# Two relational graph layers and two GCN layers over 3125 nodes

A Trainium2 kernel in raw Bass, and a series of changes to it. Each change is traced through the code, then its result is given.

The 3125 nodes form 25 groups of 128, each split into eight windows of 16, and `t.first` holds each window's first edge tile. In `relational_layer` GpSimd gathers source rows into `ring`, VectorE builds weighted one-hot factors, TensorE multiplies them into PSUM, and ScalarE moves the results back to SBUF. Alongside this, the two relational layers build 25 adjacency slabs between them, which go to `t.A_dram` for the dense GCN layers, and keep each slab's degree column in `t.deg`. VectorE, TensorE and ScalarE walk the groups through `groups`: two unrolled, eighteen in a `Fori` over pairs, and five unrolled. Counting semaphores order the engines, with thresholds computed from the group, window or slab order; a second branch handles edges in any order.

## The inputs

The reference program's inputs, by name, type and shape:

~~~text
x: float32 [3125, 128]
src: int32 [100000]
dst: int32 [100000]
edge_type_200: int32 [100000]
edge_weight1: float32 [100000, 1]
L0_gnn_V1: float32 [8, 128, 128]
L0_gnn_comp1: float32 [200, 8]
L0_gnn_loop1: float32 [128, 128]
L0_gnn_bias1: float32 [128]
L0_gnn_V2: float32 [8, 128, 128]
L0_gnn_comp2: float32 [200, 8]
L0_gnn_loop2: float32 [128, 128]
L0_gnn_bias2: float32 [128]
L1_gnn_W1: float32 [128, 128]
L1_gnn_b1: float32 [128]
L1_gnn_W2: float32 [128, 128]
L1_gnn_b2: float32 [128]
~~~

## The kernel

This version passes the check below. Parts that the changes do not touch are left out, as marked.

~~~python
from contextlib import ExitStack
import concourse.bass as bass
import numpy as np
from concourse import mybir
ALU = mybir.AluOpType
ACT = mybir.ActivationFunctionType
AX = mybir.AxisListType
F32, F16, BF16, I32 = mybir.dt.float32, mybir.dt.float16, mybir.dt.bfloat16, mybir.dt.int32
P = 128
N, D, E, R, NB = 3125, 128, 100000, 200, 8
GROUPS = -(-N // P)
LAST_ROWS = N - (GROUPS - 1) * P
TILES = 784
RAW = 7
WIN = 16
WPG = P // WIN
WINDOWS = GROUPS * WPG
LAST_WINDOWS = -(-LAST_ROWS // WIN)
SPAN = 6
CHUNK = 16
RING = 4 * CHUNK
CHUNKS = TILES // CHUNK
SRC_BLOCKS = GROUPS
AW = SRC_BLOCKS * WIN
ET = 8
ET_CHUNKS = TILES // ET
RH = R // 2
PAD_DST = 4000
EPS = 1e-5
def after(eng, sem, value):
    if isinstance(value, int) and value <= 0:
        return
    eng.wait_ge(sem, value)
def is_group(g, number):
    return isinstance(g, int) and g == number
class Chain:
    def __init__(self, eng, sem, base=0):
        self.eng, self.sem, self.at, self.count = eng, sem, base, 0
    def link(self, ins):
        self.at, self.count = self.at + 1, self.count + 1
        ins.then_inc(self.sem, 1)
        self.eng.wait_ge(self.sem, self.at)
def semaphore(nc, t, ctx, name):
    if t.second_branch and t.numbers:
        return ctx.enter_context(nc.semaphore(name, num=t.numbers.pop()))
    made = ctx.enter_context(nc.semaphore(name))
    if t.first_branch:
        t.numbers.append(made.num)
    return made
def flat(ap):
    return ap.rearrange("p a b -> p (a b)")
def one(ap, g):
    if isinstance(g, int):
        return ap[:, g, :]
    return ap[:, bass.ds(g, 1), :].rearrange("p a b -> p (a b)")
def prepare(nc, io, t):
    x, src, dst, norm = io["x"], io["src"], io["dst"], io["edge_weight1"]
    with ExitStack() as ctx:
        sb = lambda n, s, d: ctx.enter_context(nc.sbuf_tensor("pre_" + n, s, d))
        sem = lambda n: ctx.enter_context(nc.semaphore("pre_" + n))
        raw_src, raw_dst = sb("raw_src", [P, RAW, P], I32), sb("raw_dst", [P, RAW, P], I32)
        raw_norm = sb("raw_norm", [P, RAW, P], F32)
        src_f, dst_f = sb("src_f", [P, RAW, P], F32), sb("dst_f", [P, RAW, P], F32)
        stats, mv = sb("stats", [P, GROUPS, 6], F32), sb("mv", [P, GROUPS, 2], F32)
        rstd = sb("rstd", [P, GROUPS], F32)
        t_max, t_min, tile_id = sb("t_max", [P, RAW], F32), sb("t_min", [P, RAW], F32), sb("tile_id", [P, RAW], F32)
        win_lo, ring_lo = sb("win_lo", [P, WINDOWS], F32), sb("ring_lo", [P, WINDOWS], F32)
        kk = sb("kk", [P, 8], F32)
        before = sb("before", [P, RAW, WINDOWS], BF16)
        va, vb = sb("va", [P, RAW, WINDOWS], F32), sb("vb", [P, RAW, WINDOWS], F32)
        vc = sb("vc", [P, RAW, WINDOWS], F32)
        first = sb("first", [P, WINDOWS], F32)
        r1, r2 = sb("r1", [P, WINDOWS], F32), sb("r2", [P, WINDOWS], F32)
        bad, bad2 = sb("bad", [P, 1], F32), sb("bad2", [P, 1], F32)
        pos_f = sb("pos_f", [P, WINDOWS, 8], F32)
        ones_bf = sb("ones_bf", [P, P], BF16)
        ia, ib, dst_i = sb("ia", [P, TILES], I32), sb("ib", [P, TILES], I32), sb("dst_i", [P, TILES], I32)
        fa, fb = sb("fa", [P, TILES], F32), sb("fb", [P, TILES], F32)
        comp = sb("comp", [RH, 2, 2 * NB], F32)
        rest = sb("rest", [RH, 2, 2 * NB], F32)
        ps = lambda n: ctx.enter_context(nc.psum_tensor("pre_" + n, [P, 512], F32))
        ps_src, ps_dst, ps_norm = [ps("s0"), ps("s1")], [ps("d0"), ps("d1")], [ps("n0"), ps("n1")]
        ps_first, ps_bad = ps("ps_first"), ps("ps_bad")
        pads_set, consts_set = sem("pads_set"), sem("consts_set")
        x_in, src_in, dst_in, norm_in = sem("x_in"), sem("src_in"), sem("dst_in"), sem("norm_in")
        w_in, comp_in = sem("w_in"), sem("comp_in")
# ... lines 87 to 94 left out
        def edge_loads(eng, raw, flat_dram, done):
            eng.dma_start(raw[:, 0:RAW - 1, :], flat_dram[0:full].rearrange("(c q e) -> q c e", q=P, e=P)).then_inc(done, 16)
            eng.dma_start(raw[0:rows, RAW - 1, :], flat_dram[full:full + rows * P].rearrange("(q e) -> q e", e=P)).then_inc(done, 16)
            eng.dma_start(raw[rows:rows + 1, RAW - 1, 0:tail], flat_dram[full + rows * P:E].rearrange("(q e) -> q e", q=1)).then_inc(done, 16)
# ... lines 99 to 118 left out
        def _(act):
# ... lines 120 to 124 left out
            act.wait_ge(var_ready, 1)
            nc.scalar.activation(rstd[:, :], rstd[:, :], ACT.Sqrt).then_inc(sd_ready, 1)
            act.wait_ge(ve_ln, 1)
            nc.scalar.activation(t.H[:, :, :], t.H[:, :, :], ACT.Relu).then_inc(h_ready, 1)
# ... lines 129 to 162 left out
            def turn(blocks, ps_pair, done):
                for c in range(RAW):
                    ins = m.transpose(ps_pair[c // 4][:, c % 4 * P:(c % 4 + 1) * P], blocks[:, c, :], t.ident[:, :])
                ins.then_inc(done, 1)
# ... lines 167 to 175 left out
        def _(dve):
# ... lines 177 to 184 left out
            k.link(ins)
            v.tensor_scalar(rstd[:, :], mv[:, :, 1], EPS, None, ALU.add).then_inc(var_ready, 1)
            dve.wait_ge(dst_in, 48)
            v.tensor_copy(dst_f[:, :, :], raw_dst[:, :, :]).then_inc(dstf_ready, 1)
            dve.wait_ge(sd_ready, 1)
            k.link(v.reciprocal(rstd[:, :], rstd[:, :]))
            for g in range(GROUPS):
                ins = v.tensor_scalar(t.H[:, g, :], t.X[:, g, :], mv[:, g, 0:1], rstd[:, g:g + 1], ALU.subtract, ALU.mult)
            ins.then_inc(ve_ln, 1)
            dve.wait_ge(src_in, 48)
# ... lines 195 to 206 left out
            dve.wait_ge(first_done, 1)
            k.link(v.tensor_scalar(first[:, :], ps_first[:, 0:WINDOWS], float(TILES - SPAN), None, ALU.min))
            k.link(v.tensor_tensor(vb[:, :, :], first[:, :].unsqueeze(1).to_broadcast(wide),
                                   tile_id[:, :].unsqueeze(2).to_broadcast(wide), ALU.subtract))
            k.link(v.tensor_scalar(vc[:, :, :], vb[:, :, :], 0.0, None, ALU.is_gt))
            k.link(v.scalar_tensor_tensor(out=vc[:, :, :], in0=vb[:, :, :], scalar=float(1 - SPAN), in1=vc[:, :, :],
                                          op0=ALU.is_lt, op1=ALU.add))
# ... lines 214 to 227 left out
            def column(out, pair):
                v.tensor_copy(out[:, 0:cut], pair[0][:, :])
                k.link(v.tensor_copy(out[:, cut:TILES], pair[1][:, 0:TILES - cut]))
# ... lines 231 to 254 left out
class Coefficients:
    def __init__(self, nc, io, t, ctx, name):
        self.nc, self.io, self.t = nc, io, t
        sem = lambda n: semaphore(nc, t, ctx, f"{name}_{n}")
        self.etype = ctx.enter_context(nc.sbuf_tensor(f"{name}_types", [RH, 2, ET * P], I32))
        self.onehot = ctx.enter_context(nc.sbuf_tensor(f"{name}_onehot", [RH, 2, 2, ET * P], BF16))
        self.ps = ctx.enter_context(nc.psum_tensor(f"{name}_ps", [P, 512], F32))
        self.etype_in = [sem("types_in0"), sem("types_in1")]
        self.onehot_ready, self.product_done, self.coef_ready = sem("onehot_ready"), sem("product_done"), sem("coef_ready")
    def load(self, eng, m, s):
        after(eng, self.onehot_ready, m - 1)
        count = ET * P if not isinstance(m, int) else min(ET * P, E - m * ET * P)
        rows = self.io["edge_type_200"].rearrange("(a n) -> a n", a=1)
        eng.dma_start(self.etype[:, s, 0:count], rows[:, bass.ds(m * ET * P, count)].to_broadcast([RH, count]))\
           .then_inc(self.etype_in[s], 16)
    def make_onehot(self, eng, m, half_m, s):
        after(eng, self.product_done, m - 1)
        eng.wait_ge(self.etype_in[s], (half_m + 1) * 16)
        for h in range(2):
            ins = self.nc.vector.tensor_scalar(self.onehot[:, s, h, :], self.etype[:, s, :], self.t.type_id[0:RH, h:h + 1],
                                               None, ALU.is_equal)
        ins.then_inc(self.onehot_ready, 1)
# ... lines 277 to 286 left out
    def scale(self, eng, m):
        eng.wait_ge(self.product_done, m + 1)
        for l in range(2):
            ins = self.nc.vector.tensor_tensor(self.t.coef[l][:, bass.ds(m * ET, ET), :],
                                               self.ps[:, 0:ET * 2 * NB].rearrange("p (e l b) -> p l e b", l=2, b=NB)[:, l, :, :],
                                               self.t.norm[:, bass.ds(m * ET, ET)].unsqueeze(2).to_broadcast([P, ET, NB]), ALU.mult)
        ins.then_inc(self.coef_ready, 1)
class Finish:
    def __init__(self, nc, t, ctx, name, layer):
        self.nc, self.t, self.layer = nc, t, layer
        sb = lambda n, s, d: ctx.enter_context(nc.sbuf_tensor(f"{name}_{n}", s, d))
        sem = lambda n: semaphore(nc, t, ctx, f"{name}_{n}")
# ... lines 299 to 301 left out
        self.ps_h = ctx.enter_context(nc.psum_tensor(f"{name}_ps_h", [P, 512], F32))
        self.ps_o = ctx.enter_context(nc.psum_tensor(f"{name}_ps_o", [P, 512], F32))
# ... lines 304 to 313 left out
    def hold(self, act, sem, value):
        if isinstance(value, int) and value <= 0:
            return
        act.wait_ge(sem, value)
        act.sem_inc(self.sem_passed, 1)
    def act_stage(self, act, g):
        self.hold(act, self.turned, g)
        self.nc.scalar.activation(self.h_stage[:, :], one(self.t.H, g), ACT.Copy).then_inc(self.staged, 1)
        self.hold(act, self.out_done, g)
        self.hold(act, self.turned, g + 1)
        self.nc.scalar.activation(self.hT[:, :], self.ps_h[:, 0:P], ACT.Copy).then_inc(self.hT_ready, 1)
    def pe_turn(self, pe, g):
        after(pe, self.hT_ready, g)
        pe.wait_ge(self.staged, g + 1)
        self.nc.tensor.transpose(self.ps_h[:, 0:P], self.h_stage[:, :], self.t.ident[:, :]).then_inc(self.turned, 1)
    def pe_out(self, pe, g):
        t, m = self.t, self.nc.tensor
        after(pe, self.h_new if self.layer == 0 else self.parts_ready, g)
        pe.wait_ge(self.hT_ready, g + 1)
        for b in range(NB):
            m.matmul(self.ps_o[:, 0:P], self.ZT[:, b, :], t.V[self.layer][:, b, :], start=(b == 0), stop=False)
        m.matmul(self.ps_o[:, 0:P], self.hT[:, :], t.W[self.layer][:, :], start=False, stop=False)
        m.matmul(self.ps_o[:, 0:P], t.ones[0:1, :], t.bias_row[self.layer][:, :], start=False, stop=True)\
         .then_inc(self.out_done, 1)
    def pe_turn_new(self, pe, g):
        pe.wait_ge(self.hn_ready, g + 1)
        self.nc.tensor.transpose(self.ps_h[:, P:2 * P], self.hn[:, :], self.t.ident[:, :]).then_inc(self.hn_turned, 1)
    def pe_w1(self, pe, g):
        pe.wait_ge(self.hnT_ready, g + 1)
        self.nc.tensor.matmul(self.ps_o[:, P:2 * P], self.hnT[:, :], self.t.W[2][:, :], start=True, stop=True).then_inc(self.w1_done, 1)
    def act_relu(self, act, g, rows_dram):
        self.hold(act, self.out_done, g + 1)
        self.nc.scalar.activation(one(self.t.H, g), self.ps_o[:, 0:P], ACT.Relu).then_inc(self.h_new, 1)
        self.hold(act, self.h_new, g + 1)
        act.dma_start(rows_dram[bass.ds(g * P, P), :], one(self.t.H, g)).then_inc(self.rows_out, 16)
    def act_x(self, act, g):
        self.hold(act, self.xs_ready, g + 1)
        self.nc.scalar.activation(one(self.t.X, g), self.xs[:, :], ACT.Copy).then_inc(self.xs_kept, 1)
        self.hold(act, self.var_ready, g + 1)
        self.nc.scalar.activation(self.roots[:, :], self.roots[:, :], ACT.Sqrt).then_inc(self.sd_ready, 1)
    def act_hnT(self, act, g):
        self.hold(act, self.w1_done, g)
        self.hold(act, self.hn_turned, g + 1)
        self.nc.scalar.activation(self.hnT[:, :], self.ps_h[:, P:2 * P], ACT.Copy).then_inc(self.hnT_ready, 1)
    def act_parts(self, act, g, rows_dram=None):
        t, s = self.t, self.nc.scalar
        self.hold(act, self.parts_ready, g + 1)
        s.activation(one(t.HP[0], g), self.hp[:, :], ACT.Copy).then_inc(self.parts_kept, 1)
        out = t.S[0][:, bass.ds(g, 1), :, :].rearrange("p a b c -> p (a b) c")
        s.activation(out, self.parts[:, :, :], ACT.Copy).then_inc(self.parts_kept, 1)
        if rows_dram is not None:
            self.hold(act, self.parts_kept, 2 * (g + 1))
            act.dma_start(rows_dram[bass.ds(g * P, P), :], one(t.HP[0], g)).then_inc(self.rows_out, 16)
    def dve_x(self, dve, g):
# ... lines 368 to 375 left out
        self.k.link(v.bn_aggr(self.mv[:, :], self.stats[:, :]))
        v.tensor_scalar(self.roots[:, 0:1], self.mv[:, 1:2], EPS, None, ALU.add)
        v.tensor_scalar(self.roots[:, 1:2], t.deg[:, bass.ds(g, 1)], 1.0, None, ALU.add).then_inc(self.var_ready, 1)
    def dve_norm(self, dve, g):
        t, v, k = self.t, self.nc.vector, self.k
        dve.wait_ge(self.sd_ready, g + 1)
        k.link(v.reciprocal(self.roots[:, :], self.roots[:, :]))
        v.tensor_scalar(t.dinv[:, bass.ds(g, 1)], self.roots[:, 1:2], 1.0, None, ALU.mult)
        k.link(v.tensor_scalar(self.r[:, :], self.xs[:, :], self.mv[:, 0:1], self.roots[:, 0:1], ALU.subtract, ALU.mult))
        v.tensor_scalar(self.hn[:, :], self.r[:, :], 0.0, None, ALU.max).then_inc(self.hn_ready, 1)
    def dve_parts(self, dve, g):
        t, v, k = self.t, self.nc.vector, self.k
        after(dve, self.parts_kept, 2 * g)
        dve.wait_ge(self.w1_done, g + 1)
        k.link(v.tensor_scalar(self.hp[:, :], self.ps_o[:, P:2 * P], self.roots[:, 1:2], None, ALU.mult))
        split(v, k, self.hp, self.r, self.parts, self.parts_ready)
        assert k.count == 8
def split(v, k, whole, r, parts, done):
    k.link(v.tensor_scalar(parts[:, 0, :], whole[:, :], 1.0, None, ALU.mult))
    k.link(v.tensor_tensor(r[:, :], whole[:, :], parts[:, 0, :], ALU.subtract))
    k.link(v.tensor_scalar(parts[:, 1, :], r[:, :], 1.0, None, ALU.mult))
    v.tensor_tensor(parts[:, 2, :], r[:, :], parts[:, 1, :], ALU.subtract).then_inc(done, 1)
def relational_layer(nc, io, t, layer, rows_in, rows_out):
    name = f"rel{layer}"
    with ExitStack() as ctx:
        sb = lambda n, s, d: ctx.enter_context(nc.sbuf_tensor(f"{name}_{n}", s, d))
        sem = lambda n: semaphore(nc, t, ctx, f"{name}_{n}")
        ps = lambda n: ctx.enter_context(nc.psum_tensor(f"{name}_{n}", [P, 512], F32))
        idx = [sb(f"idx{i}", [P, CHUNK], I32) for i in range(2)]
        match = [sb(f"match{i}", [P, SPAN, WIN], F32) for i in range(2)]
        C = [sb(f"C{i}", [P, SPAN, NB, WIN], F32) for i in range(2)]
        Z = [sb(f"Z{i}", [P, P], F32) for i in range(2)]
# ... lines 408 to 410 left out
        idx_ready = sem("idx_ready")
        ring_even, ring_odd = sem("ring_even"), sem("ring_odd")
        z_done, t_done = sem("z_done"), sem("t_done")
        match_ready, c_ready, z_ready, zt_ready = sem("match_ready"), sem("c_ready"), sem("z_ready"), sem("zt_ready")
        passed = sem("waits_passed")
        ring = t.ring
        M = [sb(f"M{i}", [P, SPAN, AW], BF16) for i in range(2)]
        lo = [sb(f"lo{i}", [P, SPAN, P], BF16) for i in range(2)]
        A = sb("A", [P, SRC_BLOCKS, P], F16)
        ps_a = [ps("ps_a0"), ps("ps_a1")]
        m_ready, a_done, a_kept = sem("m_ready"), sem("a_done"), sem("a_kept")
        deg_done, deg_kept, a_out = sem("deg_done"), sem("deg_kept"), sem("a_out")
        co = Coefficients(nc, io, t, ctx, name) if layer == 0 else None
        block = ctx.enter_context(nc.Block())
        AHEAD = 12
        def hold(eng, s, value):
            if isinstance(value, int) and value <= 0:
                return
            eng.wait_ge(s, value)
            eng.sem_inc(passed, 1)
        def groups(eng, body):
            for parity in range(2):
                body(0, parity)
            with eng.Fori(1, 10) as pair:
                for parity in range(2):
                    body(pair, parity)
            for g in range(20, GROUPS):
                body(g // 2, g % 2)
        def slab(pair, parity):
            g = pair * 2 + parity
            if is_group(g, GROUPS - 1):
                return None
            if layer == 0:
                return (g, pair) if parity == 0 else None
            if is_group(g, GROUPS - 4):
                return GROUPS - 1, pair + 1
            return (g + 1, pair + 1 if is_group(g, GROUPS - 3) else pair) if parity == 0 else None
        def slabs_before(pair, parity):
            more = layer == 1 and isinstance(pair, int) and pair >= (GROUPS - 3) // 2
            return pair + (parity + 1 if more else parity)
        def windows(g):
            return LAST_WINDOWS if is_group(g, GROUPS - 1) else WPG
        def chunks_next(pair, parity):
            if layer or parity == 0:
                return 0
            if isinstance(pair, int):
                return min(8, max(0, ET_CHUNKS - AHEAD - 8 * pair))
            return 8
        @block.gpsimd
        def _(pool):
            g_ = nc.gpsimd
            def chunk(c, half_c, s):
                if not isinstance(c, int) or c >= 4:
                    hold(pool, z_done, (c - 2) * 4)
                landed = (ring_even, ring_odd)[s % 2]
                hold(pool, landed, CHUNK * 16 * half_c)
                g_.tensor_copy(idx[s % 2][:, :], t.idx[:, bass.ds(c * CHUNK, CHUNK)]).then_inc(idx_ready, 1)
                hold(pool, idx_ready, c + 1)
                for i in range(CHUNK):
                    g_.indirect_dma_start(ring[:, s * CHUNK + i, :], None, rows_in,
                                          bass.IndirectOffsetOnAxis(ap=idx[s % 2][:, i:i + 1], axis=0)).then_inc(landed, 16)
            for s in range(4):
# ... lines 473 to 477 left out
        if layer == 0:
            @block.sync
            def _(sp):
                for m in range(AHEAD):
                    co.load(sp, m, m % 2)
                def group(pair, parity):
                    for i in range(chunks_next(pair, parity)):
                        co.load(sp, pair * 8 + (AHEAD + i), i % 2)
                groups(sp, group)
        @block.vector
        def _(dve):
# ... lines 489 to 495 left out
            regs = [dve.alloc_register(f"{name}_first{i}") for i in range(WPG)]
            more_regs = [dve.alloc_register(f"{name}_slab_first{i}") for i in range(WPG)] if layer == 1 else None
            def build_factors(j, bj, i, start):
                s = i % 2
                after(dve, a_done, bj - 1)
                for k in range(SPAN):
                    tile = bass.ds(start + k, 1)
                    v.tensor_scalar(M[s][:, k, :], t.iota400[:, :], t.win512[:, bass.ds(j, 1)], t.key[:, tile],
                                    ALU.add, ALU.is_equal)
                    ins = v.tensor_scalar(lo[s][:, k, :], t.iota128[:, :], t.src_lo[:, tile], None, ALU.is_equal)
                ins.then_inc(m_ready, 1)
            def match_nodes(j, i, start):
                s = i % 2
                tiles = bass.ds(start, SPAN)
                shape = [P, SPAN, WIN]
                v.scalar_tensor_tensor(out=match[s][:, :, :], in0=t.dst[:, tiles].unsqueeze(2).to_broadcast(shape),
                                       scalar=t.neg_win[:, bass.ds(j, 1)],
                                       in1=t.iota16[:, :].unsqueeze(1).to_broadcast(shape),
                                       op0=ALU.add, op1=ALU.is_equal).then_inc(match_ready, 1)
            def weigh(j, i, start):
                s, tiles = i % 2, bass.ds(start, SPAN)
                after(dve, z_done, j - 1)
                dve.wait_ge(match_ready, j + 1)
                shape = [P, SPAN, NB, WIN]
                v.tensor_tensor(C[s][:, :, :, :], match[s][:, :, :].unsqueeze(2).to_broadcast(shape),
                                t.coef[layer][:, tiles, :].unsqueeze(3).to_broadcast(shape), ALU.mult).then_inc(c_ready, 1)
            def keep_deg(g, order):
                dve.wait_ge(deg_done, order + 1)
                v.tensor_scalar(t.deg[:, bass.ds(g, 1)], fin.ps_h[:, 2 * P:2 * P + 1], 1.0, None, ALU.mult).then_inc(deg_kept, 1)
            def finish(g, pair, parity, i):
                built = slab(pair, parity)
                if i == layer and built:
                    keep_deg(*built)
                if layer == 0:
                    return
                if i == 1:
                    fin.dve_x(dve, g)
                elif i == 3:
                    fin.dve_norm(dve, g)
                elif i == 7:
                    fin.dve_parts(dve, g)
            def group(pair, parity):
                g = pair * 2 + parity
                dve.load(regs, t.first[0:1, bass.ds(g * WPG, WPG)])
                starts = [dve.snap(r, min_val=0, max_val=TILES - SPAN) for r in regs]
                built, built_starts = slab(pair, parity), starts
                if layer == 1 and built:
                    dve.load(more_regs, t.first[0:1, bass.ds(built[0] * WPG, WPG)])
                    built_starts = [dve.snap(r, min_val=0, max_val=TILES - SPAN) for r in more_regs]
                chunks = chunks_next(pair, parity)
                if layer == 0:
                    made = AHEAD + pair * 8
                    dve.wait_ge(co.coef_ready, min(made, ET_CHUNKS) if isinstance(made, int) else made)
                for i in range(WPG):
                    m = pair * 8 + (AHEAD + i)
                    if i < chunks:
                        co.make_onehot(dve, m, pair * 4 + (AHEAD + i) // 2, i % 2)
                    if i < windows(g):
                        match_nodes(g * WPG + i, i, starts[i])
                    if built:
                        build_factors(built[0] * WPG + i, built[1] * WPG + i, i, built_starts[i])
                    if i < windows(g):
                        weigh(g * WPG + i, i, starts[i])
                    if 0 < i <= chunks:
                        co.scale(dve, m - 1)
                    if not (isinstance(g, int) and g == 0):
                        finish(g - 1, pair - (1 - parity), 1 - parity, i)
                if chunks == WPG:
                    co.scale(dve, pair * 8 + (AHEAD + WPG - 1))
# ... lines 565 to 568 left out
        def _(pe):
# ... lines 570 to 574 left out
            def turn(g, i):
                j = g * WPG + i
                pe.wait_ge(z_ready, j + 1)
                after(pe, zt_ready, j)
                m_.transpose(ps_t[:, 0:P], Z[i % 2][:, :], t.ident[:, :]).then_inc(t_done, 1)
            def group(pair, parity):
                g = pair * 2 + parity
                is_last, is_first, built = is_group(g, GROUPS - 1), is_group(g, 0), slab(pair, parity)
                after(pe, deg_kept, slabs_before(pair, parity))
                fin.pe_turn(pe, g)
                for i in range(WPG):
                    if i < windows(g):
                        j, s = g * WPG + i, i % 2
                        pe.load(regs, t.pos[0:1, bass.ds(j, 1), 0:SPAN].rearrange("p a b -> p (a b)"))
                        at = [pe.snap(r, min_val=0, max_val=RING - 1) for r in regs]
                        if i == 0:
                            pe.wait_ge(ring_even, (g + 1) * (16 * CHUNK))
                            pe.wait_ge(ring_odd, (g if is_last else g + 1) * (16 * CHUNK))
                        if i == WPG // 2 and not is_last:
                            pe.wait_ge(ring_even, (g + 2) * (16 * CHUNK))
                        after(pe, z_ready, j - 1)
                        pe.wait_ge(c_ready, j + 1)
                        for k in range(SPAN):
                            ins = m_.matmul(ps_z[s][:, 0:P], C[s][:, k, :, :].rearrange("p b w -> p (b w)"), one(ring, at[k]),
                                            start=(k == 0), stop=(k == SPAN - 1))
                        ins.then_inc(z_done, 1)
                    if built:
                        bj, s = built[1] * WPG + i, i % 2
                        after(pe, a_kept, bj - 1)
                        pe.wait_ge(m_ready, bj + 1)
                        for k in range(SPAN):
                            ins = m_.matmul(ps_a[s][:, 0:AW], lo[s][:, k, :], M[s][:, k, :], start=(k == 0), stop=(k == SPAN - 1))
                        ins.then_inc(a_done, 1)
                    if i < chunks_next(pair, parity):
                        co.multiply(pe, pair * 8 + (AHEAD + i), i % 2)
                    if 0 < i <= windows(g):
                        turn(g, i - 1)
                    if layer == 1 and not is_first:
                        if i == 4:
                            pe.wait_ge(fin.hT_ready, g + 1)
# ... lines 615 to 620 left out
                fin.pe_out(pe, g)
                if built:
                    pe.wait_ge(a_kept, (built[1] + 1) * WPG)
                    for b in range(SRC_BLOCKS):
                        ins = m_.matmul(fin.ps_h[:, 2 * P:2 * P + 1], A[:, b, :], t.ones16[:, 0:1],
# ... lines 626 to 632 left out
        def _(act):
            s_ = nc.scalar
            def keep_zt(g, i):
                j = g * WPG + i
                hold(act, t_done, j + 1)
                if i == 0:
                    hold(act, fin.out_done, g)
                s_.activation(fin.ZT[:, :, i * WIN:(i + 1) * WIN],
                              ps_t[:, 0:P].rearrange("p (b w) -> p b w", b=NB), ACT.Copy).then_inc(zt_ready, 1)
            def finish(g, i):
                if layer == 0 and i == 0:
                    fin.act_relu(act, g, rows_out)
                if layer == 1 and i == 1:
                    fin.act_x(act, g)
                if layer == 1 and i == 5:
                    fin.act_hnT(act, g)
                if layer == 1 and i == 7:
                    fin.act_parts(act, g)
            def group(pair, parity):
                g = pair * 2 + parity
                built = slab(pair, parity)
                fin.act_stage(act, g)
                for i in range(WPG):
                    j, s = g * WPG + i, i % 2
                    if i < windows(g):
                        hold(act, z_done, j + 1)
                        hold(act, t_done, j - 1)
                        s_.activation(Z[s][:, :], ps_z[s][:, 0:P], ACT.Copy).then_inc(z_ready, 1)
                    if built:
                        if i == 0:
                            hold(act, deg_done, built[1])
                            hold(act, a_out, built[1] * 16)
                        bj = built[1] * WPG + i
                        hold(act, a_done, bj + 1)
                        s_.activation(A[:, :, i * WIN:(i + 1) * WIN],
                                      ps_a[s][:, 0:AW].rearrange("p (b w) -> p b w", w=WIN), ACT.Copy).then_inc(a_kept, 1)
                    if 0 < i <= windows(g):
                        keep_zt(g, i - 1)
                    if not (isinstance(g, int) and g == 0):
                        finish(g - 1, i)
                if windows(g) == WPG:
                    keep_zt(g, WPG - 1)
                if built:
                    hold(act, a_kept, (built[1] + 1) * WPG)
                    act.dma_start(t.A_dram[bass.ds(built[0], 1), :, :].rearrange("a p n -> (a p) n"),
                                  A[:, :, :].rearrange("p b n -> p (b n)")).then_inc(a_out, 16)
            groups(act, group)
# ... lines 680 to 684 left out
SLOTS = 5
def dense_layer(nc, t, layer, out):
    name = f"gcn{layer}"
    last = layer == 1
    with ExitStack() as ctx:
        sb = lambda n, s, d: ctx.enter_context(nc.sbuf_tensor(f"{name}_{n}", s, d))
        sem = lambda n: semaphore(nc, t, ctx, f"{name}_{n}")
        ps = lambda n: ctx.enter_context(nc.psum_tensor(f"{name}_{n}", [P, 512], F32))
        A = [sb(f"A{s}", [P, SRC_BLOCKS, P], F16) for s in range(SLOTS)]
# ... lines 694 to 711 left out
        def _(sp):
            def load(g, s, m):
                after(sp, agg_done, g - (SLOTS - 1))
                sp.dma_start(A[s][:, :, :].rearrange("p b n -> p (b n)"),
                             t.A_dram[bass.ds(g, 1), :, :].rearrange("a p n -> (a p) n")).then_inc(a_in[s], 16)
            slots(sp, load)
# ... lines 718 to 736 left out
            def group(g, s, m):
                if last:
                    tail.store(act, g, z[s], out, z_out[s])
                else:
                    tail.act(act, g)
# ... lines 742 to 761 left out
class DenseTail:
    def __init__(self, nc, t, ctx, name, last):
        self.nc, self.t, self.last = nc, t, last
        sem = lambda n: semaphore(nc, t, ctx, f"{name}_{n}")
        self.z_ready, self.passed = sem("z_ready"), sem("waits_passed")
        self.layer = 1 if last else 0
        if not last:
            sb = lambda n, s, d: ctx.enter_context(nc.sbuf_tensor(f"{name}_{n}", s, d))
            ps = lambda n: ctx.enter_context(nc.psum_tensor(f"{name}_{n}", [P, 512], F32))
# ... lines 771 to 785 left out
    def pe_turn(self, pe, g, z):
        if isinstance(g, int) and g < 0:
            return
        after(pe, self.zT_ready, g)
        pe.wait_ge(self.z_ready, g + 1)
        self.nc.tensor.transpose(self.ps_t[:, 0:P], z[:, :], self.t.ident[:, :]).then_inc(self.turned, 1)
    def hold(self, act, sem, value):
        if isinstance(value, int) and value <= 0:
            return
        act.wait_ge(sem, value)
        act.sem_inc(self.passed, 1)
    def store(self, act, g, z, out, done):
        rows = LAST_ROWS if isinstance(g, int) and g == GROUPS - 1 else P
        self.hold(act, self.z_ready, g + 1)
        act.dma_start(out[bass.ds(g * P, rows), :], z[0:rows, :]).then_inc(done, 16)
# ... lines 801 to 810 left out
    def pe_multiply(self, pe, g):
        if isinstance(g, int) and g < 0:
            return
        pe.wait_ge(self.zT_ready, g + 1)
        after(pe, self.parts_ready, g)
        self.nc.tensor.matmul(self.ps_o[:, 0:P], self.zT[:, :], self.t.W[3][:, :], start=True, stop=True).then_inc(self.w_done, 1)
# ... lines 817 to 829 left out
        def chunks(eng, step):
            for m in range(2):
                step(m, 0, m)
            with eng.Fori(1, ET_CHUNKS // 2 - 1) as pair:
                for s in range(2):
                    step(pair * 2 + s, pair, s)
            for m in range(ET_CHUNKS - 2, ET_CHUNKS):
                step(m, m // 2, m % 2)
        @block.sync
        def _(sp):
            chunks(sp, lambda m, half_m, s: co.load(sp, m, s))
        @block.tensor
        def _(pe):
            chunks(pe, lambda m, half_m, s: co.multiply(pe, m, s))
        @block.vector
        def _(dve):
            def step(m, half_m, s):
                co.make_onehot(dve, m, half_m, s)
                co.scale(dve, m)
            chunks(dve, step)
class AnyOrder:
    def __init__(self, nc, t, ctx, name, rows_in):
        self.nc, self.t, self.rows_in, self.name = nc, t, rows_in, name
        sb = lambda n, s, d: ctx.enter_context(nc.sbuf_tensor(f"{name}_{n}", s, d))
        sem = lambda n: semaphore(nc, t, ctx, f"{name}_{n}")
# ... lines 855 to 873 left out
    def wait_rows(self, pe, tile, n):
        pe.wait_ge(self.idx_ready, n + 1)
        pe.wait_ge(self.landed, (tile + 1) * 16)
    def one_hot(self, dve, g, tile, n):
        dve.wait_ge(self.done, n + 1)
        self.nc.vector.tensor_scalar(self.match[:, :], self.t.iota128[:, :], self.t.group_lo[:, bass.ds(g, 1)],
                                     self.t.dst[:, bass.ds(tile, 1)], ALU.add, ALU.is_equal).then_inc(self.match_ready, 1)
        dve.wait_ge(self.match_ready, n + 1)
def any_order_relational(nc, t, layer, rows_in, rows_out):
    name = f"any_rel{layer}"
    with ExitStack() as ctx:
        ps = lambda n: ctx.enter_context(nc.psum_tensor(f"{name}_{n}", [P, 512], F32))
        C = ctx.enter_context(nc.sbuf_tensor(f"{name}_C", [P, NB, P], F32))
# ... lines 887 to 891 left out
        HB = NB // 2
        @block.gpsimd
        def _(pool):
            way.gather(pool)
# ... lines 896 to 918 left out
        def _(act):
            with act.Fori(0, GROUPS) as g:
# ... lines 921 to 923 left out
                if layer == 0:
                    fin.act_relu(act, g, rows_out)
                else:
                    fin.act_x(act, g)
                    fin.act_hnT(act, g)
# ... lines 929 to 931 left out
        def _(dve):
# ... lines 933 to 936 left out
            with dve.Fori(0, GROUPS) as g:
                v.memset(fin.ZT[:, :, :], 0.0).then_inc(way.cleared, 1)
                dve.wait_ge(way.cleared, g + (2 if layer == 0 else 1))
                dve.sem_inc(way.dve_passed, 1)
                with dve.Fori(0, TILES) as tile:
# ... lines 942 to 955 left out
                if layer == 1:
                    fin.dve_x(dve, g)
                    fin.dve_norm(dve, g)
                    fin.dve_parts(dve, g)
                else:
                    dve.wait_ge(fin.out_done, g + 1)
def any_order_gcn(nc, t, layer, rows_in, rows_out, out):
    name = f"any_gcn{layer}"
    last = layer == 1
    with ExitStack() as ctx:
        z = ctx.enter_context(nc.sbuf_tensor(f"{name}_z", [P, P], F32))
        ps_g = ctx.enter_context(nc.psum_tensor(f"{name}_ps_g", [P, 512], F32))
        tail = DenseTail(nc, t, ctx, name, last)
        way = AnyOrder(nc, t, ctx, name, rows_in)
        chain, stored = semaphore(nc, t, ctx, f"{name}_chain"), semaphore(nc, t, ctx, f"{name}_stored")
        block = ctx.enter_context(nc.Block())
        def groups(eng, body):
            with eng.Fori(0, GROUPS - 1) as g:
                body(g)
            body(GROUPS - 1)
        @block.gpsimd
        def _(pool):
            way.gather(pool)
        @block.tensor
        def _(pe):
            pe.sem_inc(way.done, 1)
            def group(g):
                with pe.Fori(0, TILES) as tile:
# ... lines 984 to 986 left out
                    nc.tensor.matmul(ps_g[:, 0:P], way.match[:, :], way.rows[:, :], start=True, stop=True).then_inc(way.done, 1)
                if not last:
                    pe.wait_ge(tail.z_ready, g + 1)
                    nc.tensor.transpose(tail.ps_t[:, 0:P], z[:, :], t.ident[:, :]).then_inc(tail.turned, 1)
# ... lines 991 to 994 left out
        def _(act):
            def group(g):
                if last:
                    tail.store(act, g, z, out, stored)
                else:
                    tail.hold(act, tail.turned, g + 1)
                    nc.scalar.activation(tail.zT[:, :], tail.ps_t[:, 0:P], ACT.Relu).then_inc(tail.zT_ready, 1)
# ... lines 1002 to 1008 left out
        def _(dve):
            v = nc.vector
            def group(g):
# ... lines 1012 to 1014 left out
                with dve.Fori(0, TILES) as tile:
# ... lines 1016 to 1019 left out
                    dve.wait_ge(way.sum_ready, n + 1)
                tail.combine(dve, v, Chain(dve, chain, (2 if last else 1) * g), g, z)
                if last:
                    dve.wait_ge(stored, (g + 1) * 16)
                else:
                    dve.wait_ge(tail.w_done, g + 1)
                    v.tensor_scalar(tail.hp[:, :], tail.ps_o[:, 0:P], t.dinv[:, bass.ds(g, 1)], None, ALU.mult)\
                     .then_inc(tail.parts_ready, 1)
                    dve.wait_ge(tail.parts_kept, g + 1)
# ... lines 1029 to 1031 left out
def program(nc, io, out, force_slow=False):
    t = Tensors()
    t.numbers, t.first_branch, t.second_branch = [], False, False
    with ExitStack() as ctx:
        sb = lambda n, s, d: ctx.enter_context(nc.sbuf_tensor(n, s, d))
        dram = lambda n, s, d: nc.dram_tensor(n, s, d, kind="Internal").ap()
        t.h1_dram, t.h2_dram = dram("h1_rows", (GROUPS * P, D), F32), dram("h2_rows", (GROUPS * P, D), F32)
        t.A_dram = dram("A_slabs", (GROUPS, P, SRC_BLOCKS * P), F16)
        t.X, t.H = sb("X", [P, GROUPS, D], F32), sb("H", [P, GROUPS, D], F32)
        t.V = [sb(f"V{i}", [P, NB, D], F32) for i in range(2)]
        t.W = [sb(f"W{i}", [P, D], F32) for i in range(4)]
        t.bias_row = [sb(f"bias_row{i}", [1, D], F32) for i in range(2)]
        t.bias_all = [sb(f"bias_all{i}", [P, D], F32) for i in range(2)]
        t.ident, t.ones, t.ones16 = sb("ident", [P, P], F32), sb("ones", [P, P], F32), sb("ones16", [P, 2], F16)
        t.idx = sb("idx_table", [P, TILES], I32)
        t.dst, t.norm = sb("dst_table", [P, TILES], F32), sb("norm_table", [P, TILES], F32)
        t.src_lo, t.key = sb("src_lo_table", [P, TILES], F32), sb("key_table", [P, TILES], F32)
        t.comp = sb("comp_parts", [RH, 3, 2, 2 * NB], BF16)
        t.neg_win, t.win512 = sb("neg_win", [P, WINDOWS], F32), sb("win512", [P, WINDOWS], F32)
        t.group_lo = sb("group_lo", [P, GROUPS], F32)
        t.iota16, t.iota400, t.iota128 = sb("iota16", [P, WIN], F32), sb("iota400", [P, AW], F16), sb("iota128", [P, P], F16)
        t.type_id = sb("type_id", [P, 2], F32)
        t.pos, t.first, t.slow = sb("pos", [1, WINDOWS, 8], I32), sb("first", [1, WINDOWS], I32), sb("slow", [1, 1], I32)
        t.deg, t.dinv = sb("deg", [P, GROUPS], F32), sb("dinv", [P, GROUPS], F32)
        prepare(nc, io, t)
        slow = nc.values_load(t.slow[0:1, 0:1], min_val=0, max_val=1)
        hp_rows = [dram(f"hp_rows{i}", (GROUPS * P, D), F32) for i in range(2)]
        right = lambda c, n, s, d: c.enter_context(nc.sbuf_tensor(n, s, d, side="right"))
        left = lambda c, n, s, d: c.enter_context(nc.sbuf_tensor(n, s, d))
        t.HP, t.S = [None, None], [None, None]
        t.first_branch = True
        with nc.If(slow == 0):
            with ExitStack() as parts:
                with ExitStack() as edges:
                    t.coef = [left(edges, f"coef{i}", [P, TILES, NB], F32) for i in range(2)]
                    t.ring = left(edges, "ring", [P, RING, D], F32)
                    relational_layer(nc, io, t, 0, t.h1_dram, t.h2_dram)
                    t.HP[0] = t.H
                    t.S[0] = right(parts, "hp0_parts", [P, GROUPS, 3, D], BF16)
                    relational_layer(nc, io, t, 1, t.h2_dram, None)
                t.HP[1] = right(parts, "hp1", [P, GROUPS, D], F32)
                t.S[1] = right(parts, "hp1_parts", [P, GROUPS, 3, D], BF16)
                dense_layer(nc, t, 0, out)
                dense_layer(nc, t, 1, out)
        t.first_branch, t.second_branch = False, True
        with nc.Else():
            with ExitStack() as parts:
                t.coef = [left(parts, f"any_coef{i}", [P, TILES, NB], F32) for i in range(2)]
                t.HP = [left(parts, f"any_hp{i}", [P, GROUPS, D], F32) for i in range(2)]
                t.S = [left(parts, "any_parts", [P, GROUPS, 3, D], BF16), None]
                any_order_coefficients(nc, io, t)
                any_order_relational(nc, t, 0, t.h1_dram, t.h2_dram)
                any_order_relational(nc, t, 1, t.h2_dram, hp_rows[0])
                any_order_gcn(nc, t, 0, hp_rows[0], hp_rows[1], out)
                any_order_gcn(nc, t, 1, hp_rows[1], None, out)
_INS = ["x", "src", "dst", "edge_type_200", "edge_weight1", "L0_gnn_V1", "L0_gnn_comp1", "L0_gnn_loop1", "L0_gnn_bias1",
        "L0_gnn_V2", "L0_gnn_comp2", "L0_gnn_loop2", "L0_gnn_bias2", "L1_gnn_W1", "L1_gnn_b1", "L1_gnn_W2", "L1_gnn_b2"]
def kernel(**inputs):
# ... lines 1090 to 1095 left out
    for name in _INS:
        a = _np.ascontiguousarray(inputs[name])
        arrays[f"in_{name}_dram"] = a
        io[name] = nc.dram_tensor(f"in_{name}_dram", a.shape, _mybir.dt.from_np(a.dtype), kind="ExternalInput").ap()
    out = nc.dram_tensor("out_0_dram", (N, D), _mybir.dt.float32, kind="ExternalOutput").ap()
    program(nc, io, out)
    r = _run(nc, [arrays], core_ids=[0])
    return r.results[0]["out_0_dram"]
~~~

## The check

Each version is built for the chip and then run in the instruction-level simulator with its race detector on. The run must end, and the outputs must be finite and agree with the reference within bounds. A version can fail by a data race (a PSUM bank conflict among them), a semaphore race, a deadlock, NaN or inf, wrong values, a read of memory that it has not written, or a refusal by the build. The simulator fills memory that was never written with NaN and refuses most reads of bytes that still belong to an earlier tile.

## Change 1, to the kernel above

~~~diff
--- before.py
+++ after.py
@@ -442,12 +442,11 @@
                 return None
             if layer == 0:
                 return (g, pair) if parity == 0 else None
-            if is_group(g, GROUPS - 4):
-                return GROUPS - 1, pair + 1
-            return (g + 1, pair + 1 if is_group(g, GROUPS - 3) else pair) if parity == 0 else None
+            if is_group(g, 1):
+                return GROUPS - 1, 1
+            return (g + 1, pair if is_group(g, 0) else pair + 1) if parity == 0 else None
         def slabs_before(pair, parity):
-            more = layer == 1 and isinstance(pair, int) and pair >= (GROUPS - 3) // 2
-            return pair + (parity + 1 if more else parity)
+            return pair + parity if layer == 0 or is_group(pair, 0) else pair + (parity + 1)
         def windows(g):
             return LAST_WINDOWS if is_group(g, GROUPS - 1) else WPG
         def chunks_next(pair, parity):
~~~

The change makes layer 1 build the slab of group `GROUPS - 1` during group 1 instead of group `GROUPS - 4`, and renumbers the later slabs in `slab` and `slabs_before` to match. Two things are to be checked: whether `slabs_before` equals the number of slabs built before each group, and whether `finish`, called one group later, runs `keep_deg` once for every slab that `slab` hands out.

`slab` hands out (1, 0) in group 0, (24, 1) in group 1, and `g + 1` with order `pair + 1` in every even group from 2 to 22. `slabs_before` gives 0, 1, 2, 3, 3 for groups 0 to 4 and 13 for group 24, so it equals the slabs built before each group.

`finish` for group 1 runs in group 2, the first trip of `eng.Fori(1, 10)`. It calls `slab` with `pair - 1` and parity 1, where `pair` is a loop value. `is_group(g, 1)` requires `isinstance(g, int)`, so it is false, and parity 1 returns `None`. No `keep_deg` exists for order 1, and `deg_kept` stays at 1 from group 1.

In group 2 TensorE meets `after(pe, deg_kept, slabs_before(pair, parity))` with value 2 and stops before any matmul. VectorE builds order 2 there, and `after(dve, a_done, bj - 1)` asks for 15, 16, then 17, while two slabs gave 16. Its next `keep_deg` is in group 3, behind that wait. Each engine waits for the other: a deadlock.

Verdict: it deadlocks.

Result: the version deadlocked.

~~~text
DeadlockException: Deadlock detected!
simulate(): machine quiescent with 5 timeline(s) still parked — deadlock:
  Core 0: DVE waits for PE, PE waits for DVE.
  The program has branches, so an instruction said to be still to come may never run.
  Core 0: DVE is stuck at I-27055 (FusedRegOps, just before kernel.py:502): rel1_a_done (Sem180) is 16 and must be >= 17. PE I-17821 (Matmult, kernel.py:605) would add 1, but comes 28 instructions after I-17729, where PE is stuck; 23 more instructions would add to it.
  Core 0: PE is stuck at I-17729 (RegisterAlu, just before kernel.py:328): rel1_deg_kept (Sem183) is 1 and must be >= 2. DVE I-14652 (TensorScalarPtr, kernel.py:523) would add 1, but comes 210 instructions after I-27055, where DVE is stuck; 2 more instructions would add to it.
[cut]
~~~

## Change 2, to the kernel above

~~~diff
--- before.py
+++ after.py
@@ -438,16 +438,15 @@
                 body(g // 2, g % 2)
         def slab(pair, parity):
             g = pair * 2 + parity
-            if is_group(g, GROUPS - 1):
-                return None
             if layer == 0:
-                return (g, pair) if parity == 0 else None
-            if is_group(g, GROUPS - 4):
-                return GROUPS - 1, pair + 1
-            return (g + 1, pair + 1 if is_group(g, GROUPS - 3) else pair) if parity == 0 else None
+                return (g, pair) if parity == 0 and not is_group(g, GROUPS - 1) else None
+            if is_group(g, GROUPS - 3):
+                return GROUPS - 1, pair
+            return (g, pair + 1 if is_group(g, GROUPS - 2) else pair) if parity == 1 else None
         def slabs_before(pair, parity):
-            more = layer == 1 and isinstance(pair, int) and pair >= (GROUPS - 3) // 2
-            return pair + (parity + 1 if more else parity)
+            if layer == 0:
+                return pair + parity
+            return pair + 1 if isinstance(pair, int) and pair * 2 + parity > GROUPS - 3 else pair
         def windows(g):
             return LAST_WINDOWS if is_group(g, GROUPS - 1) else WPG
         def chunks_next(pair, parity):
~~~

The change makes layer 1 build each odd group's slab during that group itself, and the slab of `GROUPS - 1` during group `GROUPS - 3`, with `slabs_before` rewritten to match. Two things are to be checked: whether `slab` gives `finish` the same slab and order one group later, across the `Fori` edges too, and whether `slabs_before` equals the slabs built before each group where `pe` waits on `deg_kept`.

In layer 1, `slab` yields (1, 0), (3, 1), up to (21, 10) in the odd groups, then (24, 11) in group 22 and (23, 12) in group 23. Group 2's `finish` calls `slab` with `pair - 1` = 0 and parity 1, giving (1, 0) by the same arithmetic on a loop value. Group 20 passes 9 and 1, giving (19, 9). Groups 23 and 24 use integers and get (24, 11) and (23, 12). All 13 slabs receive one `keep_deg`.

`slabs_before` gives 0, 0, 1, 1 for groups 0 to 3, 11 for group 22, 12 for 23 and 13 for 24, matching the slabs built. While TensorE waits, VectorE reaches `keep_deg` at `i == 1` needing from TensorE only `a_done` of order × 8, `z_done` of g × 8 and the previous slab's `deg_done`, all reached in earlier groups.

`dve_x` reads that degree column in the same step. `bn_aggr` stands between, and its `k.link` makes VectorE wait for the increment of `bn_aggr`, which also covers the earlier write of `t.deg` on the same engine.

Verdict: it passes the check.

Result: the version passed the check.

## Change 3, to the kernel above

~~~diff
--- before.py
+++ after.py
@@ -539,7 +539,7 @@
                 dve.load(regs, t.first[0:1, bass.ds(g * WPG, WPG)])
                 starts = [dve.snap(r, min_val=0, max_val=TILES - SPAN) for r in regs]
                 built, built_starts = slab(pair, parity), starts
-                if layer == 1 and built:
+                if layer == 1 and is_group(g, GROUPS - 3):
                     dve.load(more_regs, t.first[0:1, bass.ds(built[0] * WPG, WPG)])
                     built_starts = [dve.snap(r, min_val=0, max_val=TILES - SPAN) for r in more_regs]
                 chunks = chunks_next(pair, parity)
~~~

The change restricts the load of `more_regs` in layer 1 to group `GROUPS - 3`, so that `built_starts` stays equal to `starts` in every other group. Two things are to be checked: whether `slab` returns a slab at group `GROUPS - 3`, and whether in every other group that builds a slab `starts` holds the first tiles of the windows `build_factors` is given.

At group 22, which is `GROUPS - 3` and lies in the unrolled tail, `slab` returns (23, 12). The load there fetches `t.first` for windows 184 to 191, so that slab gets its own first tiles.

Everywhere else `built_starts` is `starts`, loaded from `bass.ds(g * WPG, WPG)`, the windows of `g`. In layer 1 `slab` returns `g + 1` in the other even groups up to 20, and 24 in group 21. So `build_factors` in group 0 receives windows 8 to 15 with the first tiles of windows 0 to 7. With 100000 edges over 3125 nodes, a group averages 4096 edges, or 32 tiles, and `SPAN` covers only 6.

`M` compares `t.key` of those tiles with `t.win512` of a window whose edges lie elsewhere. The slabs of 1, 3, up to 21 and of 24 therefore lose their edges, in `t.A_dram` and, through the degree matmul on `A`, in `t.deg`. All semaphore counts are unchanged, so the run ends, and the dense layers multiply by wrong adjacency and wrong `dinv`.

Verdict: it gives wrong values.

Result: the version gave wrong values.

~~~text
output 0 (3125, 128): relative error 7.846e-01 (under 2e-2 is asked for); farthest at (1819, 55): 46.61155700683594 for 12.286979675292969
~~~

## Change 4, on top of change 2

~~~diff
--- before.py
+++ after.py
@@ -15,6 +15,8 @@
 WIN = 16
 WPG = P // WIN
 WINDOWS = GROUPS * WPG
+XG = 5
+FIRST_TILES = 24
 LAST_WINDOWS = -(-LAST_ROWS // WIN)
 SPAN = 6
 CHUNK = 16
@@ -62,7 +64,7 @@
         raw_norm = sb("raw_norm", [P, RAW, P], F32)
         src_f, dst_f = sb("src_f", [P, RAW, P], F32), sb("dst_f", [P, RAW, P], F32)
         stats, mv = sb("stats", [P, GROUPS, 6], F32), sb("mv", [P, GROUPS, 2], F32)
-        rstd = sb("rstd", [P, GROUPS], F32)
+        rstd, shift = sb("rstd", [P, GROUPS], F32), sb("shift", [P, GROUPS], F32)
         t_max, t_min, tile_id = sb("t_max", [P, RAW], F32), sb("t_min", [P, RAW], F32), sb("tile_id", [P, RAW], F32)
         win_lo, ring_lo = sb("win_lo", [P, WINDOWS], F32), sb("ring_lo", [P, WINDOWS], F32)
         kk = sb("kk", [P, 8], F32)
@@ -538,7 +540,7 @@
                 dve.load(regs, t.first[0:1, bass.ds(g * WPG, WPG)])
                 starts = [dve.snap(r, min_val=0, max_val=TILES - SPAN) for r in regs]
                 built, built_starts = slab(pair, parity), starts
-                if layer == 1 and built:
+                if layer == 1 and is_group(g, GROUPS - 3):
                     dve.load(more_regs, t.first[0:1, bass.ds(built[0] * WPG, WPG)])
                     built_starts = [dve.snap(r, min_val=0, max_val=TILES - SPAN) for r in more_regs]
                 chunks = chunks_next(pair, parity)
~~~

The change restricts the load of `more_regs` to group `GROUPS - 3`, and adds two constants and a small `shift` buffer in `prepare` that no printed line uses. Two things are to be checked: whether `built[0]` equals `g` in every other layer 1 group that builds a slab, so that `starts` serves `build_factors`, and whether `prepare` still fits in SBUF with `shift`.

In the version it starts from, layer 1's `slab` returns `(g, ...)` for every odd group and `GROUPS - 1` only in group 22. `starts` is loaded from `t.first` at `bass.ds(g * WPG, WPG)`, exactly the windows `built[0] * WPG + i` when `built[0]` is `g`. Group 22 lies in the unrolled tail, where `g` is an integer, so `is_group(g, GROUPS - 3)` is true and `more_regs` receives windows 192 to 199. In the `Fori`, groups 2 to 19, the test is false, and only parity 1 builds, with `built[0]` equal to `g`. Every slab keeps its own first tiles.

`shift` is 25 fp32 values, 100 bytes a partition. The printed buffers of `program` before the branches come to about 64 KiB a partition, and those of `prepare` to about 64 KiB more. The Trainium skill's SBUF page gives about 208 KiB usable, so ample room remains, and the `ExitStack` of `prepare` closes before either branch allocates. No printed line reads `shift`, so its unwritten bytes reach no output.

Verdict: it passes the check.

Result: the version passed the check.

## Change 5, to the kernel above

~~~diff
--- before.py
+++ after.py
@@ -442,12 +442,11 @@
                 return None
             if layer == 0:
                 return (g, pair) if parity == 0 else None
-            if is_group(g, GROUPS - 4):
-                return GROUPS - 1, pair + 1
-            return (g + 1, pair + 1 if is_group(g, GROUPS - 3) else pair) if parity == 0 else None
+            if is_group(g, 1):
+                return GROUPS - 1, 1
+            return (g + 1, pair if is_group(g, 0) else pair + 1) if parity == 0 else None
         def slabs_before(pair, parity):
-            more = layer == 1 and isinstance(pair, int) and pair >= (GROUPS - 3) // 2
-            return pair + (parity + 1 if more else parity)
+            return pair + parity if layer == 0 or is_group(pair, 0) else pair + (parity + 1)
         def windows(g):
             return LAST_WINDOWS if is_group(g, GROUPS - 1) else WPG
         def chunks_next(pair, parity):
@@ -539,7 +538,7 @@
                 dve.load(regs, t.first[0:1, bass.ds(g * WPG, WPG)])
                 starts = [dve.snap(r, min_val=0, max_val=TILES - SPAN) for r in regs]
                 built, built_starts = slab(pair, parity), starts
-                if layer == 1 and built:
+                if layer == 1 and is_group(g, GROUPS - 3):
                     dve.load(more_regs, t.first[0:1, bass.ds(built[0] * WPG, WPG)])
                     built_starts = [dve.snap(r, min_val=0, max_val=TILES - SPAN) for r in more_regs]
                 chunks = chunks_next(pair, parity)
~~~

The change moves layer 1's build of the slab of `GROUPS - 1` to group 1, renumbers later slabs, and loads `more_regs` only at group `GROUPS - 3`. Two things are to be checked: whether `finish` runs `keep_deg` once for every slab, including the one built just before the `Fori`, and whether `built_starts` holds the first tiles of the built slab's windows in every group that builds one.

Group 0 builds (1, 0), and its `keep_deg` runs in group 1 with integer arguments, bringing `deg_kept` to 1. Group 1 builds (24, 1), and its `finish` falls in group 2, the first `Fori` trip. There `slab` gets a loop value, `is_group(g, 1)` is false for anything but an `int`, and parity 1 returns `None`. The degree of order 1 is never kept.

TensorE opens group 2 with a wait for `deg_kept` of 1 + 0 + 1 = 2 and issues no matmul. VectorE, building order 2, passes `a_done` waits of 15 and 16 and stops at `i` = 2 on 17, since groups 0 and 1 gave 8 each. The next increment of `deg_kept` belongs to group 3, after that stop, and the seventeenth `a_done` comes after TensorE's wait. The circle is closed.

`built_starts` is a second fault: group 0 builds windows 8 to 15, and group 1 windows 192 to 199, from their own groups' `starts`. That would only spoil values in the output, while the deadlock in group 2 keeps the run from ending.

Verdict: it deadlocks.

Result: the version deadlocked.

~~~text
DeadlockException: Deadlock detected!
simulate(): machine quiescent with 5 timeline(s) still parked — deadlock:
  Core 0: PE waits for DVE, DVE waits for PE.
  The program has branches, so an instruction said to be still to come may never run.
  Core 0: PE is stuck at I-17597 (RegisterAlu, just before kernel.py:328): rel1_deg_kept (Sem183) is 1 and must be >= 2. DVE I-14553 (TensorScalarPtr, kernel.py:523) would add 1, but comes 211 instructions after I-26903, where DVE is stuck; 2 more instructions would add to it.
  Core 0: DVE is stuck at I-26903 (FusedRegOps, just before kernel.py:502): rel1_a_done (Sem180) is 16 and must be >= 17. PE I-17689 (Matmult, kernel.py:605) would add 1, but comes 28 instructions after I-17597, where PE is stuck; 23 more instructions would add to it.
[cut]
~~~
